# A change to a kernel

A Trainium2 kernel in Tile for eight cores. Each change is traced through the code before it is run; then its result is given, and at the end why.

## The inputs

From the reference program:

~~~python
kernel_name = 'mk_recurrent_d1_jaxref_r8_56355d'
~~~

The reference program's inputs, by name, type and shape, before any split over the cores:

~~~text
L0_attn_x: bfloat16 [4, 1024, 256]
L0_attn_w_q: bfloat16 [256, 256]
L0_attn_w_k: bfloat16 [256, 64]
L0_attn_w_v: bfloat16 [256, 64]
L0_attn_w_o: bfloat16 [256, 256]
L0_attn_attn_norm_w: bfloat16 [256]
L0_attn_moe_norm_w: bfloat16 [256]
L0_attn_gate_w: bfloat16 [256, 8]
L0_attn_w1: bfloat16 [8, 256, 128]
L0_attn_w3: bfloat16 [8, 256, 128]
L0_attn_w2: bfloat16 [8, 128, 256]
L0_ffn_gate_w: bfloat16 [704, 256]
L0_ffn_up_w: bfloat16 [704, 256]
L0_ffn_down_w: bfloat16 [256, 704]
L0_ffn_gate_s: bfloat16 [704]
L0_ffn_up_s: bfloat16 [704]
L0_ffn_down_s: bfloat16 [256]
~~~

## The kernel

This version passes the check below.

~~~python
from contextlib import ExitStack
import numpy as np
import concourse.bass as bass
import concourse.tile as tile
from concourse import mybir
from concourse.masks import make_identity
F32 = mybir.dt.float32
BF = mybir.dt.bfloat16
FP = mybir.dt.float16
FR = mybir.dt.float32r
AF = mybir.ActivationFunctionType
ALU = mybir.AluOpType
AX = mybir.AxisListType
ET = mybir.EngineType
EPS = 1e-5
NEG = -30000.0
def input_shard_spec():
    return {}
def _tables():
    half = 8
    inv = 1.0 / (10000.0 ** (np.arange(half, dtype=np.float64) / half))
    part = np.arange(128)
    a, i64 = part % 2, part // 2
    par = np.stack([a, 1 - a])
    posk = 128 * np.arange(8)[None, None, :] + (2 * i64 + par)[:, :, None]
    posq = 256 * np.arange(4)[None, None, :] + 2 * part[None, :, None] + np.arange(2)[:, None, None]
    def cs(pos, scale):
        ang = pos[..., None].astype(np.float32) * inv.astype(np.float32)
        c, s = np.cos(ang.astype(np.float64)) * scale, np.sin(ang.astype(np.float64)) * scale
        cc = np.repeat(c, 2, axis=-1)
        ss = np.stack([-s, s], axis=-1).reshape(cc.shape)
        return cc, ss
    kc, ks = cs(posk, 1.0)
    qc, qs = cs(posq, 0.25)
    mrow = -1.5 * np.sqrt(np.log(1.0 + posq))
    mask = np.where((2 * i64 + par)[:, :, None] > 2 * np.arange(64)[None, None, :] + np.arange(2)[:, None, None], NEG, 0.0)
    tab = np.concatenate([kc.reshape(2, 128, 128), ks.reshape(2, 128, 128), qc.reshape(2, 128, 64), qs.reshape(2, 128, 64), mrow, mask], 2)
    return tab.astype(np.float32)
def _tables_full():
    inv = (1.0 / (10000.0 ** (np.arange(8, dtype=np.float64) / 8))).astype(np.float32)
    ang = np.arange(1024, dtype=np.float32)[:, None] * inv[None, :]
    c, s = np.cos(ang.astype(np.float64)), np.sin(ang.astype(np.float64))
    rope = np.concatenate([np.repeat(c, 2, axis=-1), np.stack([-s, s], axis=-1).reshape(1024, 16)], 1)
    mask = np.where(np.arange(-1024, 1024)[None, :] > np.arange(128)[:, None], -1e30, 0.0)
    return rope.astype(np.float32), mask.astype(np.float32)
def kernel(tc, ins, outs):
    nc = tc.nc
    out = outs[0]
    V, S, G, PE = nc.vector, nc.scalar, nc.gpsimd, nc.tensor
    tab_d = nc.inline_tensor(_tables(), name="tabs")
    rope_np, fmask_np = _tables_full()
    rope_d = nc.inline_tensor(rope_np, name="rope_full")
    fmask_d = nc.inline_tensor(fmask_np, name="mask_full")
    x = ins["L0_attn_x"]
    with (
        tc.sbuf_pool(name="cst", bufs=1) as cst,
        tc.sbuf_pool(name="wk", bufs=2) as wk,
        tc.psum_pool(name="pss", bufs=2) as pss,
        tc.psum_pool(name="pso", bufs=1) as pso,
        tc.psum_pool(name="psm", bufs=3) as psm,
    ):
        wq = cst.tile([128, 2, 384], BF, name="wq")
        S.dma_start(out=wq[:, :, 256:320], in_=ins["L0_attn_w_k"].rearrange("(c d) n -> d c n", d=128))
        S.dma_start(out=wq[:, :, 320:384], in_=ins["L0_attn_w_v"].rearrange("(c d) n -> d c n", d=128))
        S.dma_start(out=wq[:, :, 0:256], in_=ins["L0_attn_w_q"].rearrange("(c d) n -> d c n", d=128))
        nwT = cst.tile([128, 2, 2], BF, name="nwT")
        S.dma_start(out=nwT[:, 0], in_=ins["L0_attn_attn_norm_w"][:].rearrange("(c d) -> d c", d=128))
        pid = nc.sync.partition_id()
        p_sp = pid % 2
        xb = x[bass.ds(pid // 2, 1), :, :].rearrange("b (j i p) d -> i (b j) p d", i=128, p=2)
        xs = cst.tile([128, 2, 4, 256], BF, name="xs")
        tab = cst.tile([128, 452], F32, name="tab_s")
        for j0, j1 in ((0, 1), (1, 4)):
            for a in range(2):
                nc.sync.dma_start(out=xs[:, a, j0:j1], in_=xb[:, j0:j1, bass.ds(p_sp if a == 0 else 1 - p_sp, 1), :].rearrange("i j a d -> i j (a d)"))
        nc.sync.dma_start(out=tab[:], in_=tab_d[bass.ds(p_sp, 1), :, :].rearrange("a p f -> (a p) f"))
        tabk_c = tab[:, 0:128].rearrange("p (b f) -> p b f", b=8)
        tabk_s = tab[:, 128:256].rearrange("p (b f t) -> p b f t", b=8, t=2)
        maskf = tab[:, 388:452]
        sc_b = cst.tile([128, 2, 6], BF, name="sc_b")
        dsB = cst.tile([128, 256], BF, name="dsB")
        nc.sync.dma_start(out=dsB[:], in_=ins["L0_ffn_down_s"][:].partition_broadcast(128))
        for n, nm in enumerate(("L0_ffn_gate_s", "L0_ffn_up_s")):
            nc.sync.dma_start(out=sc_b[:, n, 0:5], in_=ins[nm][0:640].rearrange("(k p) -> p k", p=128))
            nc.sync.dma_start(out=sc_b[:, n, 5:6], in_=ins[nm][576:704].rearrange("(k p) -> p k", p=128))
        gT = cst.tile([128, 2, 2, 704], BF, name="gT")
        dT = cst.tile([128, 6, 256], BF, name="dT")
        for n, nm in enumerate(("L0_ffn_gate_w", "L0_ffn_up_w")):
            for c in range(2):
                nc.sync.dma_start_transpose(gT[:, n, c, :], ins[nm][:, c * 128:(c + 1) * 128])
        for k in range(6):
            i0 = min(128 * k, 576)
            nc.sync.dma_start_transpose(dT[:, k, :], ins["L0_ffn_down_w"][:, i0:i0 + 128])
        wo = cst.tile([128, 2, 256], BF, name="wo")
        nc.sync.dma_start(out=wo[:], in_=ins["L0_attn_w_o"].rearrange("(c d) n -> d c n", d=128))
        gw = cst.tile([128, 2, 8], BF, name="gw")
        nc.sync.dma_start(out=gw[:], in_=ins["L0_attn_gate_w"].rearrange("(c d) n -> d c n", d=128))
        nc.sync.dma_start(out=nwT[:, 1], in_=ins["L0_attn_moe_norm_w"][:].rearrange("(c d) -> d c", d=128))
        w1 = cst.tile([128, 2, 8, 128], BF, name="w1")
        w3 = cst.tile([128, 2, 8, 128], BF, name="w3")
        w2 = cst.tile([128, 8, 256], BF, name="w2")
        for c in range(2):
            nc.sync.dma_start(out=w1[:, c], in_=ins["L0_attn_w1"][:, c * 128:(c + 1) * 128, :].rearrange("e d i -> d e i"))
            nc.sync.dma_start(out=w3[:, c], in_=ins["L0_attn_w3"][:, c * 128:(c + 1) * 128, :].rearrange("e d i -> d e i"))
        nc.sync.dma_start(out=w2[:], in_=ins["L0_attn_w2"].rearrange("e i d -> i e d"))
        epsb = cst.tile([128, 2], F32, name="epsb")
        V.memset(epsb[:, 0:1], EPS)
        V.memset(epsb[:, 1:2], EPS * EPS)
        dum = cst.tile([128, 2], F32, name="dum")
        S.activation(dum[:, 0:1], epsb[:, 0:1], AF.Sqrt)
        mhalf = cst.tile([128, 1], F32, name="mhalf")
        G.memset(mhalf[:], -0.5)
        identf = cst.tile([128, 128], F32, name="identf")
        make_identity(nc, identf[:])
        identh = cst.tile([128, 128], FP, name="identh")
        G.tensor_copy(identh[:], identf[:])
        ident = cst.tile([128, 128], BF, name="ident")
        G.tensor_copy(ident[:], identf[:])
        zero = cst.tile([128, 512], BF, name="zero")
        V.memset(zero[:], 0.0)
        Kp = cst.tile([128, 8, 4, 64], FP, name="Kp")
        V.memset(Kp[:, :, :, 48:64].bitcast(mybir.dt.uint16), 0x3C00)
        Qp = cst.tile([128, 4, 16, 64], FP, name="Qp")
        G.memset(Qp[:, :, :, 48:64], 0.0)
        Va = cst.tile([128, 8, 4, 32], FP, name="Va")
        G.memset(Va[:, :, :, 17:32], 0.0)
        G.memset(Va[:, :, :, 16:17], 1.0)
        wr = cst.tile([128, 2, 384], FR, name="wr")
        S.copy(wr[:, :, 256:384], wq[:, :, 256:384])
        for c in range(2):
            for gp in range(2):
                S.copy(wr[:, c, 128 * gp:128 * gp + 128].rearrange("p (r g f) -> p r g f", r=4, g=2),
                       wq[:, c, 128 * gp:128 * gp + 128].rearrange("p (g r f) -> p r g f", r=4, g=2))
        nwf = cst.tile([128, 2, 2], F32, name="nwf")
        V.tensor_copy(nwf[:, 0], nwT[:, 0])
        xnT = cst.tile([128, 2, 4, 128, 2], FR, name="xnT")
        xoT = cst.tile([128, 2, 4, 128], FP, name="xoT")
        xno = cst.tile([128, 4, 256], FP, name="xno")
        KT = [cst.tile([128, 2, 8, 128], FP, name=f"KT{gg}") for gg in range(2)]
        for gg in range(2):
            G.memset(KT[gg][64 - 64 * gg:128 - 64 * gg], 0.0)
        QT = cst.tile([128, 2, 4, 4, 128], FP, name="QT")
        gff = cst.tile([128, 4, 256], BF, name="gff")
        hd = cst.tile([128, 6, 512], BF, name="hd")
        maskb = cst.tile([128, 64], BF, name="maskb")
        scf = cst.tile([128, 2, 6], F32, name="scf")
        sch = cst.tile([128, 6], F32, name="sch")
        scp = cst.tile([128, 6], F32, name="scp")
        mine = [cst.tile([128, 256], BF, name=f"mine{j}") for j in range(4)]
        rzs = cst.tile([128, 4, 16], F32, name="rzs")
        okm = cst.tile([128, 16], BF, name="okm")
        G.memset(okm[:], 0.0)
        oks = cst.tile([128, 8, 16], BF, name="oks")
        ones = cst.tile([128, 1], BF, name="ones")
        G.memset(ones[:], 1.0)
        every = [cst.tile([128, 8, 256], BF, name=f"every{j}") for j in range(4)]
        lnst = {}
        def stats(t0, t1):
            n = t1 - t0
            st = cst.tile([128, 2, n, 6], F32, name=f"st{t0}")
            mv = cst.tile([128, 2, n, 2], F32, name=f"mv{t0}")
            for u in range(n):
                for a in range(2):
                    V.bn_stats(st[:, a, u], xs[:, a, t0 + u])
                    V.bn_aggr(mv[:, a, u], st[:, a, u])
            sd = cst.tile([128, 3, n], F32, name=f"sd{t0}")
            rr = cst.tile([128, 3, n], F32, name=f"rr{t0}")
            nb = cst.tile([128, n], F32, name=f"nb{t0}")
            def finish():
                if t0 < 2:
                    S.activation(sd[:, 0:2], mv[:, :, :, 1], AF.Sqrt, bias=epsb[:, 1:2], scale=1.0 + EPS)
                    S.activation(sd[:, 2], mv[:, 0, :, 1], AF.Sqrt, bias=epsb[:, 0:1])
                    if t0 == 1:
                        S.activation(dum[:, 1:2], sd[:, 0, 0:1], AF.Exp)
                    yield
                    V.reciprocal(rr[:], sd[:])
                else:
                    G.tensor_scalar(sd[:, 0:2], mv[:, :, :, 1], 1.0 + EPS, EPS * EPS, ALU.mult, ALU.add)
                    G.tensor_scalar(sd[:, 2], mv[:, 0, :, 1], EPS, 0.0, ALU.add, ALU.add)
                    G.tensor_tensor(rr[:], sd[:], mhalf[:].unsqueeze(2).to_broadcast([128, 3, n]), ALU.pow)
                    yield
                for u in range(n):
                    V.tensor_scalar(nb[:, u:u + 1], mv[:, 0, u, 0:1], rr[:, 2, u:u + 1], -1.0, ALU.mult, ALU.mult)
                    lnst[t0 + u] = (mv[:, :, u], rr[:, :, u], nb[:, u:u + 1])
                yield
            return finish()
        def center(j):
            mv, rr, nb = lnst[j]
            xc = wk.tile([128, 2, 256], F32, name="xc")
            for a in range(2):
                V.tensor_scalar(xc[:, a], xs[:, a, j], mv[:, a, 0:1], rr[:, a:a + 1], ALU.subtract, ALU.mult)
            return xc
        heavy = [False]
        def prep(j, xc, pre=False):
            for _ in (0,):
                pTs = []
                big = pss.tile([128, 2, 512], F32, name="sp") if pre else None
                for c in range(2):
                    pT = big[:, c, 0:256].rearrange("p (a i) -> p a i", a=2) if pre else psm.tile([128, 2, 128], F32, name="pT", tag="m")
                    for a in range(2):
                        PE.transpose(pT[:, a], xc[:, a, c * 128:(c + 1) * 128], identf[:])
                    pTs.append(pT)
                yield
                if j == 2:
                    yield
                    yield
                for c in range(2):
                    S.activation(xnT[:, c, j].rearrange("p i a -> p a i"), pTs[c][:] if not pre else pTs[c], AF.Copy, scale=nwf[:, 0, c:c + 1])
                yield
            b0 = 2 * j
            pk = psm.tile([128, 2, 128], F32, name="pk", tag="m")
            for hh in range(2):
                for c in range(2):
                    PE.matmul(pk[:, hh], xnT[:, c, j, 64 * hh:64 * hh + 64].rearrange("p i a -> p (i a)"), wr[:, c, 256:384], start=c == 0, stop=c == 1)
            pq = psm.tile([128, 256], F32, name="pq", tag="m")
            for c in range(2):
                PE.matmul(pq[:], xnT[:, c, j, :, 0], wr[:, c, 0:256], start=c == 0, stop=c == 1)
            yield
            heavy[0] = not pre
            def krope():
                k1 = wk.tile([128, 2, 4, 16], F32, name="k1")
                k2 = wk.tile([128, 2, 4, 8, 2], F32, name="k2")
                k3 = wk.tile([128, 2, 4, 16], F32, name="k3")
                V.tensor_tensor(k1[:], pk[:, :, 0:64].rearrange("p h (g f) -> p h g f", g=4),
                                tabk_c[:, b0:b0 + 2].unsqueeze(2).to_broadcast([128, 2, 4, 16]), ALU.mult)
                kv = pk[:, :, 0:64].rearrange("p h (g f t) -> p h g f t", g=4, t=2)
                for t in range(2):
                    V.tensor_tensor(k2[:, :, :, :, t], kv[:, :, :, :, 1 - t],
                                    tabk_s[:, b0:b0 + 2, :, t].unsqueeze(2).to_broadcast([128, 2, 4, 8]), ALU.mult)
                V.tensor_tensor(k3[:], k1[:], k2[:].rearrange("p h g f t -> p h g (f t)"), ALU.add)
                kp = Kp[:, b0:b0 + 2].rearrange("p b g s -> p (b g) s")
                k3v = k3[:].rearrange("p h g f -> p (h g) f")
                G.tensor_copy(kp[:, :, 0:16], k3v)
                V.tensor_copy(kp[:, :, 32:48], k3v)
                V.tensor_tensor(kp[:, :, 16:32], k3v, kp[:, :, 32:48], ALU.subtract)
                (S.copy if j == 0 else V.tensor_copy)(Va[:, b0:b0 + 2, :, 0:16], pk[:, :, 64:128].rearrange("p h (g f) -> p h g f", g=4))
            qc = tab[:, 256 + 16 * j:272 + 16 * j]
            qs = tab[:, 320 + 16 * j:336 + 16 * j].rearrange("p (f t) -> p f t", t=2)
            q1 = wk.tile([128, 16, 16], F32, name="q1")
            q2 = wk.tile([128, 16, 8, 2], F32, name="q2")
            q3 = wk.tile([128, 16, 16], F32, name="q3")
            qp = Qp[:, j]
            def qrope():
                V.tensor_tensor(q1[:], pq[:].rearrange("p (h f) -> p h f", h=16), qc.unsqueeze(1).to_broadcast([128, 16, 16]), ALU.mult)
                qv = pq[:].rearrange("p (h f t) -> p h f t", h=16, t=2)
                for t in range(2):
                    V.tensor_tensor(q2[:, :, :, t], qv[:, :, :, 1 - t], qs[:, :, t].unsqueeze(1).to_broadcast([128, 16, 8]), ALU.mult)
            def qslots():
                (G if j == 3 else V).tensor_tensor(q3[:], q1[:], q2[:].rearrange("p h f t -> p h (f t)"), ALU.add)
                (S.copy if pre else G.tensor_copy)(qp[:, :, 0:32].rearrange("p h (u f) -> p h u f", u=2), q3[:].unsqueeze(2).to_broadcast([128, 16, 2, 16]))
            def qbound():
                l1 = wk.tile([128, 16], F32, name="l1")
                V.tensor_reduce(l1[:], q3[:], axis=AX.X, op=ALU.add, apply_absolute_value=True)
                V.tensor_scalar(qp[:, :, 48], l1[:], tab[:, 384 + j:385 + j], None, ALU.mult)
                (G if j == 3 else V).tensor_tensor(qp[:, :, 32:48], q3[:], qp[:, :, 0:16], ALU.subtract)
            def ktrans():
                if j == 0:
                    pkt = pss.tile([128, 2, 1024], FP, name="sp0", tag="sp")[:, 0, 0:512].rearrange("p (g h i) -> p g h i", g=2, h=2)
                else:
                    pkt = psm.tile([128, 2, 2, 128], FP, name="pkt", tag="m")[:]
                for hh in range(2):
                    for gp in range(2):
                        PE.transpose(pkt[:, gp, hh], Kp[:, b0 + hh, 2 * gp:2 * gp + 2].rearrange("p g s -> p (g s)"), identh[:])
                yield
                for gg in range(2):
                    (S.copy if j == 0 else V.tensor_copy)(KT[gg][64 * gg:64 * gg + 64, :, b0:b0 + 2, :], pkt[64 * gg:64 * gg + 64])
                yield
            def qtrans():
                pqt = psm.tile([128, 2, 4, 128], FP, name="pqt", tag="m")
                for gp in range(2):
                    for r in range(4):
                        PE.transpose(pqt[:, gp, r], Qp[:, j, 8 * gp + 2 * r:8 * gp + 2 * r + 2].rearrange("p g s -> p (g s)"), identh[:])
                yield
                if j == 0:
                    V.tensor_copy(QT[:, 0, j], pqt[:, 0])
                    S.copy(QT[:, 1, j], pqt[:, 1])
                else:
                    V.tensor_copy(QT[:, :, j], pqt[:])
                yield
            if j == 1:
                qrope()
                yield
                qslots()
                qbound()
                krope()
                yield
                yield from qtrans()
                yield from ktrans()
                return
            krope()
            qrope()
            qslots()
            if not pre:
                yield
                yield
            qbound()
            heavy[0] = False
            yield
            yield from ktrans()
            yield from qtrans()
        def own(j):
            mv, rr, nb = lnst[j]
            if j == 0:
                S.activation(xno[:, j], xs[:, 0, j], AF.Identity, bias=nb, scale=rr[:, 2:3])
            else:
                V.tensor_scalar(xno[:, j], xs[:, 0, j], mv[:, 0, 0:1], rr[:, 2:3], ALU.subtract, ALU.mult)
        def ownT(jj):
            pX = psm.tile([128, 2, 2, 128], FP, name="pX", tag="m")
            for u in range(2):
                for c in range(2):
                    PE.transpose(pX[:, c, u], xno[:, 2 * jj + u, c * 128:(c + 1) * 128], identh[:])
            yield
            S.copy(xoT[:, :, 2 * jj:2 * jj + 2], pX[:])
            yield
        def ffn_scales():
            G.tensor_copy(nwf[:, 1], nwT[:, 1])
            G.tensor_copy(scf[:], sc_b[:])
            G.tensor_scalar(sch[:], scf[:, 0], 0.5, 0.0, ALU.mult, ALU.add)
            G.tensor_tensor(scp[:], sch[:], scf[:, 1], ALU.mult)
            G.memset(scp[0:64, 5:6], 0.0)
            G.tensor_scalar(dsB[:], dsB[:], 0.5, 0.0, ALU.mult, ALU.add)
        def ffn_scale_down(k):
            G.tensor_tensor(dT[:, k], dT[:, k], dsB[:], ALU.mult)
        early = [False]
        def ffn_hidden(k):
            i0 = min(128 * k, 576)
            pg = psm.tile([128, 512], F32, name="pg", tag="m")
            for c in range(2):
                PE.matmul(pg[:], gT[:, 0, c, i0:i0 + 128], xoT[:, c].rearrange("p j i -> p (j i)"), start=c == 0, stop=c == 1)
            yield
            th = wk.tile([128, 512], BF, name="thf")
            S.activation(th[:], pg[:], AF.Tanh, scale=sch[:, k:k + 1])
            sg = wk.tile([128, 512], BF, name="sg")
            V.scalar_tensor_tensor(sg[:], th[:], 1.0, pg[:], ALU.add, ALU.mult)
            early[0] = False
            yield
            pu = psm.tile([128, 512], F32, name="pu", tag="m")
            for c in range(2):
                PE.matmul(pu[:], gT[:, 1, c, i0:i0 + 128], xoT[:, c].rearrange("p j i -> p (j i)"), start=c == 0, stop=c == 1)
            yield
            V.scalar_tensor_tensor(hd[:, k, :], pu[:], scp[:, k:k + 1], sg[:], ALU.mult, ALU.mult)
            early[0] = k < 5
            yield
        def ffn_out(j):
            py = psm.tile([128, 256], F32, name="py", tag="m")
            for k in range(6):
                PE.matmul(py[:], hd[:, k, j * 128:(j + 1) * 128], dT[:, k], start=k == 0, stop=k == 5)
            yield
            th = wk.tile([128, 256], BF, name="thg")
            S.activation(th[:], py[:], AF.Tanh)
            V.scalar_tensor_tensor(gff[:, j], th[:], 1.0, py[:], ALU.add, ALU.mult)
            yield
        units = [(j, b, gp) for j in range(4) for b in range(2 * j + 2) for gp in range(2)]
        sps, Os, aos = {}, {}, {}
        def geom(n):
            j, b, gp = units[n]
            lo = 64 if b == 2 * j + 1 else 0
            return j, b, gp, lo, 128 - lo
        def scores(n):
            if n >= len(units):
                return
            j, b, gp, lo, w = geom(n)
            sp = sps[n] if n in sps else pss.tile([128, 2, 512], F32, name="sp")
            diag = b >= 2 * j
            for gg in range(2):
                PE.matmul(sp[:, gg, 0:4 * w], KT[gg][:, gp, b, :], QT[:, gp, j, :, lo:128], start=True, stop=not diag)
            if diag:
                for gg in range(2):
                    PE.matmul(sp[:, gg, 0:4 * w].rearrange("p (r q) -> p r q", r=4)[:, :, 0:64], ident[:],
                              maskb[:].unsqueeze(1).to_broadcast([128, 4, 64]), start=False, stop=True)
            sps[n] = sp
        def expo(n):
            j, b, gp, lo, w = geom(n)
            pt = wk.tile([128, 2, 512], BF, name="pt", bufs=4)
            S.activation(pt[:, :, 0:4 * w], sps.pop(n)[:, :, 0:4 * w], AF.Exp)
            return pt
        def pv(n, pts):
            j, b, gp, lo, w = geom(n)
            if b == 0:
                Os[j] = pso.tile([128, 4, 128], F32, name="O")
            for g in range(4):
                PE.matmul(Os[j][32 * g:32 * g + 32, :, lo:128], Va[:, b, g, :], pts[g // 2][:, g % 2, 0:4 * w].rearrange("p (r q) -> p r q", r=4),
                          start=b == 0, stop=b == 2 * j + 1, tile_position=(0, 32 * g))
        def finalize(j):
            ot = wk.tile([128, 4, 128], F32, name="ot")
            if j == 3:
                S.copy(ot[:, 0:2], Os[j][:, 0:2])
                V.tensor_copy(ot[:, 2:4], Os[j][:, 2:4])
            else:
                S.copy(ot[:], Os[j][:])
            aos[j] = ot
        def gap():
            yield
            yield
        def post(j, narrow=False, tail=False):
            yield from post_tile(None, xno[:, j], gff[:, j], xs[:, 0, j], mine[j][:], j, narrow, tail)
        def post_tile(ao, xn, gf, xr, dst, j=None, narrow=False, tail=False):
            if tail:
                both0 = pss.tile([128, 2, 512], F32, name="sp")
            def fill(n):
                if tail:
                    for i in range(n):
                        PE.matmul(both0[:, i % 2, :], zero[:, 0:128], zero[:], start=True, stop=True)
            fill(3)
            if ao is None:
                pao = psm.tile([128, 4, 4, 32], F32, name="pao", tag="m")
                for r in range(4):
                    PE.transpose(pao[:, r].rearrange("p g f -> p (g f)"), aos[j][:, r], identf[:])
                fill(3)
                yield
                rz = rzs[:, j].rearrange("p (a b) -> p a b", a=4)
                V.reciprocal(rz, pao[:, :, :, 16])
                ao = wk.tile([128, 16, 16], FP, name="ao")
                V.tensor_tensor(ao[:].rearrange("p (g r) f -> p r g f", g=4), pao[:, :, :, 0:16], rz.unsqueeze(3).to_broadcast([128, 4, 4, 16]), ALU.mult)
                yield
            pat = psm.tile([128, 2, 128], FP, name="pat", tag="m")
            for c in range(2):
                PE.transpose(pat[:, c], ao[:].rearrange("p h f -> p (h f)")[:, c * 128:(c + 1) * 128], identh[:])
            fill(2)
            yield
            aoT = wk.tile([128, 2, 128], FP, name="aoT")
            V.tensor_copy(aoT[:], pat[:])
            yield
            po = psm.tile([128, 256], F32, name="po", tag="m")
            for c in range(2):
                PE.matmul(po[:], aoT[:, c], wo[:, c], start=c == 0, stop=c == 1)
            fill(9)
            yield
            s1 = wk.tile([128, 256], F32, name="s1")
            V.tensor_tensor(s1[:], po[:], xn, ALU.add)
            if tail:
                clip = wk.tile([128, 64], F32, name="clip")
                V.tensor_scalar(clip[:], rzs[:].rearrange("p a b -> p (a b)"), 1e-30, 1e30, ALU.max, ALU.min)
                V.tensor_tensor(clip[:], clip[:], rzs[:].rearrange("p a b -> p (a b)"), ALU.is_equal)
                V.tensor_reduce(okm[:, 0:1], clip[:], axis=AX.X, op=ALU.min)
            if j in (1, 2):
                yield
                yield
            sq = wk.tile([128, 256], BF, name="sq")
            ss = wk.tile([128, 1], F32, name="ss")
            S.activation(sq[:], s1[:], AF.Square, accum_out=ss[:])
            yield
            yield
            rstd = wk.tile([128, 1], F32, name="rstd")
            ms = wk.tile([128, 1], F32, name="ms")
            V.tensor_scalar(ms[:], ss[:], 1.0 / 256, EPS, ALU.mult, ALU.add)
            G.tensor_tensor(rstd[:], ms[:], mhalf[:], ALU.pow)
            hm = wk.tile([128, 256], FP, name="hm")
            V.tensor_scalar(hm[:], s1[:], rstd[:], None, ALU.mult)
            if tail:
                send_flag()
            base = wk.tile([128, 256], F32, name="base")
            def make_base():
                G.tensor_tensor(base[:], s1[:], gf, ALU.mult)
                G.tensor_tensor(base[:], base[:], xr, ALU.add)
            if tail:
                make_base()
            yield
            pht = psm.tile([128, 2, 128], FP, name="pht", tag="m")
            for c in range(2):
                PE.transpose(pht[:, c], hm[:, c * 128:(c + 1) * 128], identh[:])
            yield
            hmT = wk.tile([128, 2, 128], FP, name="hmT")
            for c in range(2):
                V.tensor_scalar(hmT[:, c], pht[:, c], nwf[:, 1, c:c + 1], None, ALU.mult)
            yield
            hT = wk.tile([128, 8, 128], BF, name="hT")
            cw = wk.tile([128, 8], BF, name="cw")
            def proj(w, hh, dst):
                for e4 in range(4):
                    for c in range(2):
                        PE.matmul(dst[:, e4], w[:, c, hh * 4 + e4], hmT[:, c], start=c == 0, stop=c == 1)
            def gu(hh):
                pg = psm.tile([128, 4, 128], F32, name="pg2", tag="m")
                pu = psm.tile([128, 4, 128], F32, name="pu2", tag="m")
                proj(w1, hh, pg)
                proj(w3, hh, pu)
                return pg, pu
            def silu(pg):
                sg = wk.tile([128, 4, 128], BF, name="sg2")
                if tail:
                    S.activation(sg[:], pg[:], AF.Silu)
                else:
                    th2 = wk.tile([128, 4, 128], BF, name="th2")
                    S.activation(th2[:], pg[:], AF.Tanh, scale=0.5)
                    V.scalar_tensor_tensor(sg[:], th2[:], 1.0, pg[:], ALU.add, ALU.mult)
                return sg
            def mul(sg, pu):
                su = wk.tile([128, 4, 128], BF, name="su2")
                V.tensor_tensor(su[:], pu[:], sg[:], ALU.mult)
                return su
            def act(pg, pu):
                return mul(silu(pg), pu)
            def cmat(hh):
                pc = psm.tile([128, 4, 128], F32, name="pc2", tag="m")
                for e4 in range(4):
                    e = hh * 4 + e4
                    PE.matmul(pc[:, e4], cw[:, e:e + 1].to_broadcast([128, 128]), ident[:], start=True, stop=True)
                return pc
            pl = psm.tile([128, 8], F32, name="pl", tag="m")
            for c in range(2):
                PE.matmul(pl[:], hmT[:, c], gw[:, c], start=c == 0, stop=c == 1)
            if tail:
                pg0 = both0[:, 0].rearrange("p (e t) -> p e t", e=4)
                pu0 = pss.tile([128, 2, 512], F32, name="sp")[:, 0].rearrange("p (e t) -> p e t", e=4)
                pg1 = psm.tile([128, 4, 128], F32, name="pg2", tag="m")
                proj(w1, 0, pg0)
                proj(w3, 0, pu0)
                proj(w1, 1, pg1)
            elif not narrow:
                gu0 = gu(0)
            yield
            lg = wk.tile([128, 8], F32, name="lg")
            V.tensor_copy(lg[:], pl[:])
            mx = wk.tile([128, 8], F32, name="mx")
            V.max(mx[:], lg[:])
            nb_ = wk.tile([128, 1], F32, name="nb_")
            V.tensor_scalar(nb_[:], mx[:, 0:1], mx[:, 1:2], -0.5, ALU.add, ALU.mult)
            ge = wk.tile([128, 8], F32, name="ge")
            V.tensor_scalar(ge[:], lg[:], mx[:, 1:2], 0.5 if tail else 0.25, ALU.is_ge, ALU.mult)
            th = wk.tile([128, 8], F32, name="th")
            def weights():
                S.activation(th[:], lg[:], AF.Tanh, bias=nb_[:])
                V.scalar_tensor_tensor(cw[:], th[:], 1.0, ge[:], ALU.add, ALU.mult)
            if narrow:
                yield
                gu0 = gu(0)
                yield
                weights()
            if tail:
                sg0 = silu(pg0)
                weights()
                pc0 = cmat(0)
                pu1 = psm.tile([128, 4, 128], F32, name="pu2", tag="m")
                proj(w3, 1, pu1)
                sg1 = silu(pg1)
                su0 = mul(sg0, pu0)
                V.tensor_tensor(hT[:, 0:4], pc0[:], su0[:], ALU.mult)
                pc1 = cmat(1)
                pcs = wk.tile([128, 4, 128], BF, name="pcs")
                S.copy(pcs[:], pc1[:])
                su1 = mul(sg1, pu1)
                V.tensor_tensor(hT[:, 4:8], pcs[:], su1[:], ALU.mult)
            else:
                su0 = act(*gu0)
                yield
                gu1 = gu(1)
                yield
                if not narrow:
                    weights()
                su1 = act(*gu1)
                yield
                pc = [cmat(hh) for hh in range(2)]
                yield
                for hh, su in enumerate((su0, su1)):
                    V.tensor_tensor(hT[:, 4 * hh:4 * hh + 4], pc[hh][:], su[:], ALU.mult)
                make_base()
            yield
            py = psm.tile([128, 256], F32, name="py2", tag="m")
            for e in range(8):
                PE.matmul(py[:], hT[:, e], w2[:, e], start=e == 0, stop=e == 7)
            yield
            s2 = wk.tile([128, 256], F32, name="s2")
            V.tensor_tensor(s2[:], py[:], gf, ALU.mult)
            (V if tail else G).tensor_tensor(dst, s2[:], base[:], ALU.add)
            yield
        with ExitStack() as es:
            es.enter_context(tc.manual_schedule(engines={ET.PE, ET.Activation, ET.DVE, ET.Pool}))
            def chain(*gens):
                for g in gens:
                    yield from (g() if callable(g) else g)
            def run(g, parts):
                for _ in range(parts):
                    next(g, None)
            warm = pss.tile([128, 2, 512], F32, name="sp")
            for n in range(10):
                PE.matmul(warm[:, n % 2, 0:240], zero[:, 0:128], zero[:, 0:240], start=True, stop=True)
            def keep_warm(n):
                for i in range(n):
                    PE.matmul(sps[0][:, i % 2, :], zero[:, 0:128], zero[:], start=True, stop=True)
            fin0 = stats(0, 1)
            run(fin0, 2)
            p0 = prep(0, center(0), pre=True)
            run(p0, 1)
            fin1 = stats(1, 2)
            run(p0, 1)
            run(fin1, 1)
            fin2 = stats(2, 3)
            run(fin2, 1)
            G.tensor_copy(maskb[:], maskf)
            run(p0, 1)
            run(fin1, 1)
            p1 = prep(1, center(1), pre=True)
            run(p1, 2)
            sps[0] = pss.tile([128, 2, 512], F32, name="sp")
            keep_warm(3)
            run(p0, 2)
            run(p1, 1)
            run(p0, 1)
            run(p1, 1)
            keep_warm(1)
            run(p0, 2)
            scores(0)
            run(p1, 1)
            scores(1)
            run(fin2, 1)
            ffn_scales()
            cc = flag = okinc = None
            def send(j):
                nonlocal cc
                if cc is None:
                    cc = es.enter_context(tc.collective(replica_groups=[list(range(8))], shared_outs=[e[:] for e in every] + [oks[:]], sems=5))
                inc = cc.remote_dma_broadcast_einops(every[j][:], mine[j][:], remote_sem=cc.sems[j], repeat="R p f -> S p R f")
                if j == 3:
                    load_flag()
                cc.wait_inc(cc.sems[j], inc, acquire=[every[j][:]])
                for b in range(4):
                    nc.sync.dma_start(out=out[b, 256 * j:256 * j + 256, :].rearrange("(i p) d -> i p d", p=2), in_=every[j][:, 2 * b:2 * b + 2])
            def send_flag():
                nonlocal okinc
                okinc = cc.remote_dma_broadcast_einops(oks[:], okm[:], remote_sem=cc.sems[4], repeat="R p f -> S p R f")
            def load_flag():
                nonlocal flag
                cc.wait_inc(cc.sems[4], okinc, acquire=[oks[:]])
                okb = wk.tile([128, 1], BF, name="okb")
                V.tensor_reduce(okb[:], oks[:, :, 0], axis=AX.X, op=ALU.min)
                pcount = psm.tile([128, 1], F32, name="pcount", tag="m")
                PE.matmul(pcount[0:1, :], okb[:], ones[:], start=True, stop=True)
                bad = cst.tile([128, 1], mybir.dt.int32, name="bad")
                V.tensor_scalar(bad[0:1, :], pcount[0:1, :], 127.5, None, ALU.is_lt)
                flag = nc.values_load(bad[0:1, 0:1])
            def sends(j):
                send(j)
                yield
                yield
            cur = [0]
            early[0] = False
            def hold(n):
                while cur[0] < n:
                    yield
            laneA = chain(p1, lambda: prep(2, xcs[2]), lambda: prep(3, xcs[3]),
                          lambda: post(0, True), lambda: sends(0), lambda: post(1, True), lambda: sends(1))
            laneB = chain(ownT(0), ownT(1), *[f for k in range(6) for f in ((lambda k=k: ffn_hidden(k)),)], *[(lambda j=j: ffn_out(j)) for j in range(4)], lambda: hold(26), lambda: post(2, True), lambda: sends(2))
            pts = []
            xcs = {}
            fin = None
            next(laneA)
            for n in range(len(units)):
                cur[0] = n
                pts.append(expo(n))
                if fin is not None:
                    finalize(fin)
                    fin = None
                if n == 2:
                    fin3 = stats(3, 4)
                    run(fin3, 1)
                if n == 5:
                    run(fin3, 1)
                if n in (0, 1, 3, 5):
                    own({0: 0, 1: 1, 3: 2, 5: 3}[n])
                if n == 0:
                    scores(2)
                run(laneA, 1)
                if n == 0:
                    xcs[2] = center(2)
                if n >= 5:
                    run(laneB, 1)
                if n == 6:
                    xcs[3] = center(3)
                ahead = early[0] and not heavy[0]
                if ahead:
                    run(laneB, 1)
                if n:
                    scores(n + 2)
                j, b, gp, lo, w = geom(n)
                if gp == 1:
                    pv(n, pts[-2:])
                    if b == 2 * j + 1:
                        fin = j
                run(laneA, 1)
                if n >= 4 and not ahead:
                    run(laneB, 1)
                if 6 <= n < 12:
                    ffn_scale_down(n - 6)
            finalize(3)
            S.activation(dum[:, 1:2], epsb[:, 0:1], AF.Silu)
            p3 = post(3, tail=True)
            more = True
            while more:
                a1 = next(p3, 1)
                a2 = next(laneA, 1)
                a3 = next(laneB, 1)
                more = not (a1 and a2 and a3)
            send(3)
        with tc.If(flag != 0), tc.sbuf_pool(name="slow", bufs=1) as sl:
            kT = sl.tile([16, 4, 1024], F32, name="kT")
            Vb = sl.tile([128, 8, 64], F32, name="Vb")
            def norm(xt):
                st = sl.tile([128, 6], F32, name="st_s")
                mv = sl.tile([128, 2], F32, name="mv_s")
                V.bn_stats(st[:], xt)
                V.bn_aggr(mv[:], st[:])
                sd = sl.tile([128, 2], F32, name="sd_s")
                S.activation(sd[:, 0:1], mv[:, 1:2], AF.Sqrt, bias=epsb[:, 1:2], scale=1.0 + EPS)
                S.activation(sd[:, 1:2], mv[:, 1:2], AF.Sqrt, bias=epsb[:, 0:1])
                rr = sl.tile([128, 2], F32, name="rr_s")
                V.reciprocal(rr[:], sd[:])
                xc = sl.tile([128, 256], F32, name="xc_s")
                V.tensor_scalar(xc[:], xt, mv[:, 0:1], rr[:, 0:1], ALU.subtract, ALU.mult)
                xT = sl.tile([128, 2, 128], FR, name="xT_s")
                pT = psm.tile([128, 2, 128], F32, name="pT_s", tag="m")
                for c in range(2):
                    PE.transpose(pT[:, c], xc[:, c * 128:(c + 1) * 128], identf[:])
                for c in range(2):
                    V.tensor_scalar(xT[:, c], pT[:, c], nwf[:, 0, c:c + 1], None, ALU.mult)
                return xT, mv, rr
            def rope(o, p, tb, nh):
                t1 = sl.tile([128, 16, 16], F32, name="t1_s")
                t2 = sl.tile([128, 16, 8, 2], F32, name="t2_s")
                V.tensor_tensor(t1[:, 0:nh], p.rearrange("p (h f) -> p h f", h=nh), tb[:, 0:16].unsqueeze(1).to_broadcast([128, nh, 16]), ALU.mult)
                pv_ = p.rearrange("p (h f t) -> p h f t", h=nh, t=2)
                sn = tb[:, 16:32].rearrange("p (f t) -> p f t", t=2)
                for t in range(2):
                    V.tensor_tensor(t2[:, 0:nh, :, t], pv_[:, :, :, 1 - t], sn[:, :, t].unsqueeze(1).to_broadcast([128, nh, 8]), ALU.mult)
                V.tensor_tensor(o, t1[:, 0:nh], t2[:, 0:nh].rearrange("p h f t -> p h (f t)"), ALU.add)
            with tc.For_i(0, 4) as b:
                with tc.For_i(0, 8) as k:
                    xt = sl.tile([128, 256], BF, name="xt")
                    nc.sync.dma_start(out=xt[:], in_=x[bass.ds(b, 1), bass.ds(k * 128, 128), :].rearrange("b p d -> (b p) d"))
                    xT, _, _ = norm(xt[:])
                    pk = psm.tile([128, 128], F32, name="pk_s", tag="m")
                    for c in range(2):
                        PE.matmul(pk[:], xT[:, c], wr[:, c, 256:384], start=c == 0, stop=c == 1)
                    kr = sl.tile([128, 4, 16], F32, name="kr_s")
                    rq = sl.tile([128, 32], F32, name="rq")
                    nc.sync.dma_start(out=rq[:], in_=rope_d[bass.ds(k * 128, 128), :])
                    rope(kr[:], pk[:, 0:64], rq, 4)
                    V.tensor_copy(Vb[:, bass.ds(k, 1)], pk[:, 64:128].unsqueeze(1))
                    pt_ = psm.tile([16, 4, 128], F32, name="pt_s", tag="m")
                    for g in range(4):
                        PE.transpose(pt_[:, g], kr[:, g], identf[:])
                    V.tensor_copy(kT[:, :, bass.ds(k * 128, 128)], pt_[:])
                with tc.For_i(0, 8) as t:
                    xt = sl.tile([128, 256], BF, name="xt")
                    nc.sync.dma_start(out=xt[:], in_=x[bass.ds(b, 1), bass.ds(t * 128, 128), :].rearrange("b p d -> (b p) d"))
                    rq = sl.tile([128, 32], F32, name="rq")
                    nc.sync.dma_start(out=rq[:], in_=rope_d[bass.ds(t * 128, 128), :])
                    fm = sl.tile([128, 1024], F32, name="fm")
                    nc.sync.dma_start(out=fm[:], in_=fmask_d[:, bass.ds(1024 - t * 128, 1024)])
                    xT, mv, rr = norm(xt[:])
                    xn = sl.tile([128, 256], FP, name="xn_s")
                    V.tensor_scalar(xn[:], xt[:], mv[:, 0:1], rr[:, 1:2], ALU.subtract, ALU.mult)
                    pq = psm.tile([128, 256], F32, name="pq_s", tag="m")
                    for c in range(2):
                        PE.matmul(pq[:], xT[:, c], wr[:, c, 0:256], start=c == 0, stop=c == 1)
                    qr = sl.tile([128, 16, 16], F32, name="qr_s", tag="xc_s")
                    rope(qr[:], pq[:], rq, 16)
                    qT = sl.tile([16, 16, 128], F32, name="qT_s")
                    for h4 in range(4):
                        pt_ = psm.tile([16, 4, 128], F32, name="pt_s", tag="m")
                        for u in range(4):
                            PE.transpose(pt_[:, u], qr[:, 8 * (h4 // 2) + 2 * u + h4 % 2], identf[:])
                        V.tensor_copy(qT[:, 4 * h4:4 * h4 + 4], pt_[:])
                    ao = sl.tile([128, 16, 16], FP, name="ao_s")
                    with tc.For_i(0, 4) as g, tc.For_i(0, 4) as u:
                        h = g * 4 + u
                        sp = pss.tile([128, 2, 512], F32, name="sp")
                        qh = sl.tile([16, 128], F32, name="qh")
                        V.tensor_copy(qh[:], qT[:, bass.ds(h, 1)].rearrange("p a q -> p (a q)"))
                        for w in range(2):
                            PE.matmul(sp[:, w], qh[:], kT[:, bass.ds(g, 1), 512 * w:512 * w + 512].rearrange("p a k -> p (a k)"), start=True, stop=True)
                        sm = sl.tile([128, 1024], F32, name="sm")
                        V.tensor_tensor(sm[:], sp[:].rearrange("p u k -> p (u k)"), fm[:], ALU.add)
                        mx = sl.tile([128, 1], F32, name="mx_s")
                        V.tensor_reduce(mx[:], sm[:], axis=AX.X, op=ALU.max)
                        V.tensor_scalar(mx[:], mx[:], -0.25, None, ALU.mult)
                        zs = sl.tile([128, 1], F32, name="zs")
                        S.activation(sm[:], sm[:], AF.Exp, bias=mx[:], scale=0.25, accum_out=zs[:])
                        pT2 = sl.tile([128, 8, 128], F32, name="pT2")
                        for w in range(2):
                            ptt = psm.tile([128, 4, 128], F32, name="ptt", tag="m")
                            for v in range(4):
                                k = 4 * w + v
                                PE.transpose(ptt[:, v], sm[:, k * 128:(k + 1) * 128], identf[:])
                            V.tensor_copy(pT2[:, 4 * w:4 * w + 4], ptt[:])
                        poh = psm.tile([128, 16], F32, name="poh", tag="m")
                        for k in range(8):
                            PE.matmul(poh[:], pT2[:, k], Vb[:, k, bass.ds(g * 16, 16)], start=k == 0, stop=k == 7)
                        V.reciprocal(zs[:], zs[:])
                        V.tensor_scalar(ao[:, bass.ds(h, 1)], poh[:].unsqueeze(1), zs[:], None, ALU.mult)
                    pX = psm.tile([128, 2, 128], FP, name="pX_s", tag="m")
                    for c in range(2):
                        PE.transpose(pX[:, c], xn[:, c * 128:(c + 1) * 128], identh[:])
                    xnTs = sl.tile([128, 2, 128], FP, name="xnT_s")
                    V.tensor_copy(xnTs[:], pX[:])
                    hds = sl.tile([128, 6, 128], BF, name="hd_s")
                    for k in range(6):
                        i0 = min(128 * k, 576)
                        pgu = [psm.tile([128, 128], F32, name="pgu_s", tag="m") for _ in range(2)]
                        for n in range(2):
                            for c in range(2):
                                PE.matmul(pgu[n][:], gT[:, n, c, i0:i0 + 128], xnTs[:, c], start=c == 0, stop=c == 1)
                        th = sl.tile([128, 128], BF, name="th_s")
                        S.activation(th[:], pgu[0][:], AF.Tanh, scale=sch[:, k:k + 1])
                        sg = sl.tile([128, 128], BF, name="sg_s")
                        V.scalar_tensor_tensor(sg[:], th[:], 1.0, pgu[0][:], ALU.add, ALU.mult)
                        V.scalar_tensor_tensor(hds[:, k], pgu[1][:], scp[:, k:k + 1], sg[:], ALU.mult, ALU.mult)
                    py = psm.tile([128, 256], F32, name="py_s", tag="m")
                    for k in range(6):
                        PE.matmul(py[:], hds[:, k], dT[:, k], start=k == 0, stop=k == 5)
                    thg = sl.tile([128, 256], BF, name="thg_s")
                    S.activation(thg[:], py[:], AF.Tanh)
                    gfs = sl.tile([128, 256], BF, name="gf_s")
                    V.scalar_tensor_tensor(gfs[:], thg[:], 1.0, py[:], ALU.add, ALU.mult)
                    res = sl.tile([128, 256], BF, name="res_s")
                    for _ in post_tile(ao, xn[:], gfs[:], xt[:], res[:]):
                        pass
                    nc.sync.dma_start(out=out[bass.ds(b, 1), bass.ds(t * 128, 128), :].rearrange("b p d -> (b p) d"), in_=res[:])
~~~

## The check

Each version is built for the chip and then run in the instruction-level simulator with its race detector on. The run must end, and the outputs must be finite and agree with the reference within bounds. A version can fail by a data race, a semaphore race, a deadlock, NaN or inf, wrong values, a read of memory that it has not written, or a refusal by the build. The simulator fills memory that was never written with NaN and refuses most reads of bytes that still belong to an earlier tile. Tile gives a tile its slot at its first write; tiles of one tag take their slots in the order in which the code first writes them, while other ready work may be reordered; a deadlock over slots is found when the kernel is built.

## Change 1, to the kernel above

~~~diff
--- before.py
+++ after.py
@@ -383,11 +383,7 @@
                           start=b == 0, stop=b == 2 * j + 1, tile_position=(0, 32 * g))
         def finalize(j):
             ot = wk.tile([128, 4, 128], F32, name="ot")
-            if j == 3:
-                S.copy(ot[:, 0:2], Os[j][:, 0:2])
-                V.tensor_copy(ot[:, 2:4], Os[j][:, 2:4])
-            else:
-                S.copy(ot[:], Os[j][:])
+            S.copy(ot[:], Os[j][:])
             aos[j] = ot
         def gap():
             yield
@@ -401,7 +397,7 @@
                 if tail:
                     for i in range(n):
                         PE.matmul(both0[:, i % 2, :], zero[:, 0:128], zero[:], start=True, stop=True)
-            fill(3)
+            fill(2)
             if ao is None:
                 pao = psm.tile([128, 4, 4, 32], F32, name="pao", tag="m")
                 for r in range(4):
@@ -640,7 +636,7 @@
                     yield
             laneA = chain(p1, lambda: prep(2, xcs[2]), lambda: prep(3, xcs[3]),
                           lambda: post(0, True), lambda: sends(0), lambda: post(1, True), lambda: sends(1))
-            laneB = chain(ownT(0), ownT(1), *[f for k in range(6) for f in ((lambda k=k: ffn_hidden(k)),)], *[(lambda j=j: ffn_out(j)) for j in range(4)], lambda: hold(26), lambda: post(2, True), lambda: sends(2))
+            laneB = chain(ownT(0), gap(), ownT(1), *[f for k in range(6) for f in ((lambda k=k: ffn_hidden(k)),)], *[(lambda j=j: ffn_out(j)) for j in range(4)], lambda: hold(26), lambda: post(2, True), lambda: sends(2))
             pts = []
             xcs = {}
             fin = None
~~~

### Trace

1. Hunks in order.
 (a) `finalize`: for j=3 the split between Scalar and Vector becomes one `S.copy(ot[:], Os[j][:])`. It touches `ot` (wk, 2 slots) and `O` (pso, 1 slot).
 (b) `post_tile`: the first `fill(3)` becomes `fill(2)`. It touches only `both0` (pss tag `sp`), and only when `tail`.
 (c) `laneB`: `gap()` goes between `ownT(0)` and `ownT(1)`. It moves every later laneB step; tag `m` (3 slots), `xoT`, `hd` and `gff` are involved.

2. Hunk (a). Is every byte of `ot` written? The copy spans [128, 4, 128], as for j=0..2. `O` is 2 KiB per partition, one bank. At b=0, lo=0 and the four g cover 128 partitions, so all of `O` is written. The source is PSUM and the output fp32 SBUF, legal for Scalar. The readers, `PE.transpose(pao[:, r]..., aos[j][:, r], identf[:])`, now depend on one writer, and Tile emits that wait. The slot of `ot` for j=3 is that of j=1, last read by post(1)'s first step, long before the end.

3. Hunk (b). `fill(2)` writes `both0[:, 0, :]` and `both0[:, 1, :]`; the dropped third matmul rewrote half 0. Does anything read those values? Half 0 becomes `pg0`, and `proj(w1, 0, pg0)` writes all four e4 columns with `start=c == 0` before `silu(pg0)`. Half 1 has no reader. Nothing rests on the third matmul.

4. Hunk (c), legality: `gap` is a generator defined above with two yields; `chain` does `g() if callable(g) else g`, and a generator object is iterated directly. So laneB gains exactly two steps.

5. Step clock for laneB. One step at n=4 (`n >= 4 and not ahead`, early False), then two per n from 5, whether through `ahead` or the end-of-loop run. Steps 2m and 2m+1 fall at n=4+m.
 ownT(0): 1-2; gap: 3-4; ownT(1): 5-6; six `ffn_hidden` of four yields: 7-30; `ffn_out(j)`: matmuls at 31+2j, `gff` write at 32+2j.
 ownT(1) starts at the end of n=6, after own(2) at n=3 and own(3) at n=5. Its `xoT` copy, step 6, comes before step 7 reads `xoT`.

6. Does laneA now read `gff[:, 0]` before it is written? That read is in `make_base()` of post(0).
 LaneA takes steps 2n+1 and 2n+2 in iteration n. p1 had five yields before the loop and one from `next(laneA)`, so yields 7-9 are steps 1-3. prep(2) has 12 yields: steps 4-15. prep(3) has 10: 16-25. post(0) starts at 26, that is n=12.
 Yields in post(0, narrow): pao 1, ao 2, pat 3, aoT 4, po 5, sq 6 and 7, hm 8, pht 9, hmT 10, pl 11, lg 12, gu0 13, su0 14, gu1 15, su1 16, pc 17, `make_base` 18. The last is laneA step 43, the first run of n=21.
 `gff[:, 0]` is written at laneB step 32, m=16, first run of n=20. Written one iteration earlier, so the order holds, though two more laneB steps would have broken it.

7. The other `gff` rows. Row 1: step 34, n=21; post(1) starts at laneA step 48 and, with its two extra yields, reaches `make_base` at 67, n=33. Row 2: step 36, n=22; row 3: step 38, n=23. post(2) and post(3) come later.
 `ffn_scale_down` runs at n=6..11, and the first `ffn_out` is now step 31, n=19.

8. `hold(26)`: laneB enters it at step 39, n=23, and leaves at the first run of n=26 as before. From there laneB's alignment with laneA is unchanged, post(1) against post(2) included. finalize(2) runs at n=24, before post(2).

9. Could the shifted interleaving exhaust tag `m`? Before n=26 laneB holds at most one live `m` tile across a yield: `pX`, `pg`, `pu` or `py`, each read in the next step. LaneA holds at most two: the two `pT`, pk with pq, `pg2` with `pu2`, or the two `pc2`. The maximum is 2+1=3 at any alignment, so program order itself always completes. In wk, `thf`, `sg` and `thg` have one live tile each against two slots.

10. `early` and `heavy` only choose which place in the iteration takes the second laneB step. A step run early touches no `sp` slot and step 9 leaves it a slot of tag `m`, so `scores(n + 2)` is not blocked by it. send(0) falls at laneA step 46, n=22, now among `ffn_out(2)` and `ffn_out(3)`; it touches `mine[0]` and `every[0]` only, disjoint from `gff` and `hd`.

11. Weighing: no fault found. The riskiest access is post(0)'s read of `gff[:, 0]` in `make_base()` at n=21, closed by `V.scalar_tensor_tensor(gff[:, j], ...)` at n=20. Arithmetic is unchanged. The forecast is a pass.

Verdict before the run: it passes the check (chance of passing: 95 in 100).

### Result

The version passed the check.

## Why change 1 passed

A near version deadlocked:

~~~text
concourse.bass_interp.DeadlockException: Deadlock detected!
Tile su2_1239 (needed by I-1240, InstTensorTensor from kernel.py::490) is waiting for a slot of tag 'su2' (without tag= or offset=, a tile's tag is its name) of pool 'wk' (bufs=2); all of that tag's slots are held by su2_1153, su2_1200.
Tile pg2_1247 (needed by I-1249, InstMatmult from kernel.py::472) is waiting for a slot of tag 'm' of pool 'psm' (bufs=3); all of that tag's slots are held by pc2_1223, pc2_1228, pu2_1203.
If the tiles on a line above must be live at the same time, raise bufs= for their tag or give some of them another tag.
[cut]
~~~

From that version to this one:

~~~diff
--- before.py
+++ after.py
@@ -384,9 +384,5 @@
         def finalize(j):
             ot = wk.tile([128, 4, 128], F32, name="ot")
-            if j == 3:
-                S.copy(ot[:, 0:2], Os[j][:, 0:2])
-                V.tensor_copy(ot[:, 2:4], Os[j][:, 2:4])
-            else:
-                S.copy(ot[:], Os[j][:])
+            S.copy(ot[:], Os[j][:])
             aos[j] = ot
         def gap():
@@ -402,5 +398,5 @@
                     for i in range(n):
                         PE.matmul(both0[:, i % 2, :], zero[:, 0:128], zero[:], start=True, stop=True)
-            fill(3)
+            fill(2)
             if ao is None:
                 pao = psm.tile([128, 4, 4, 32], F32, name="pao", tag="m")
@@ -641,5 +637,5 @@
             laneA = chain(p1, lambda: prep(2, xcs[2]), lambda: prep(3, xcs[3]),
                           lambda: post(0, True), lambda: sends(0), lambda: post(1, True), lambda: sends(1))
-            laneB = chain(ownT(0), ownT(1), *[f for k in range(6) for f in ((lambda k=k: ffn_hidden(k)),)], *[(lambda j=j: ffn_out(j)) for j in range(4)], lambda: hold(25), lambda: post(2, True), lambda: sends(2))
+            laneB = chain(ownT(0), gap(), ownT(1), *[f for k in range(6) for f in ((lambda k=k: ffn_hidden(k)),)], *[(lambda j=j: ffn_out(j)) for j in range(4)], lambda: hold(26), lambda: post(2, True), lambda: sends(2))
             pts = []
             xcs = {}
~~~

The easiest place to break is the overlap of post(1) and post(2): both use tag `su2` of `wk` (two slots) and tag `m` (three). The two run interleaved, and `hold(26)` sets how far post(2) trails post(1).

LaneA starts post(1) at step 48 (n=23). It makes `su0` at step 63 (n=31), `su1` at 65 (n=32), the `pc2` pair at 66 (n=32), and its `hT` products, which free all four, at 67 (first laneA run of n=33). With `hold(26)`, post(2) issues `gu(0)` later in that same n=33 and its `su0` at that iteration's end, so slots are free.

With `hold(25)`, post(2) runs one iteration earlier: `gu(0)` between post(1)'s `su1` and `pc2` pair, and its `su0` at the end of n=32. That third `su2` stands on Vector ahead of post(1)'s `hT` products, the only readers that free the first two. The message fits: `su2_1239` waits while `su2_1153, su2_1200` (likely post(1)'s pair) are held, and `pc2_1223, pc2_1228, pu2_1203` fill `m` against `pg2_1247`, likely post(2)'s `gu(1)`.

The deciding rule comes from the code and message: under `tc.manual_schedule`, a tile must not be requested ahead of the same-engine instruction that frees its slot. `gap()` is absorbed, since laneB reaches the hold at n=23.

On a chip. No chip run of this version is shown, and a pass in the simulator leaves that open.

The trace in hindsight. Step 8 decided it: `hold(26)` absorbs the gap and keeps post(2)'s alignment. The recounted clock stands: `gff[:, 0]` at laneB step 32 (n=20), `make_base` at laneA step 43 (n=21), first `ffn_out` at step 31 (n=19).

Step 10 is false in "touches `mine[0]` and `every[0]` only": send(0) also opens the collective over all of `every` and `oks`, uses `cc.sems[0]`, and stores to `out`. Step 1's "touches only `both0`" leaves out the read of `zero`, and its "moves every later laneB step" is too wide: the hold absorbs the gap, so post(2) and sends(2) do not move, as step 8 says. None of these alters the result.

Step 9 counts slots only before n=26; the post(1)/post(2) overlap, where the near version deadlocked, was closed as unchanged and not counted. The pass settles that doubt.

To carry over. When steps are added to one of two interleaved generator lanes under a manual schedule, recount where a `hold` absorbs them, then check that, whenever all of a tag's slots are held, an instruction that frees one comes before the next request for that tag.
